# A change to a kernel

A Trainium2 kernel in raw Bass. Each change is traced through the code before it is run; then its result is given, and at the end why.

## The reference

~~~python
import numpy as np
import jax
import jax.numpy as jnp
def _softmax(x, axis=-1):
    return jax.nn.softmax(x, axis=axis)
def _gelu(x):
    return jax.nn.gelu(x, approximate=True)
def _silu(x):
    return jax.nn.silu(x)
def _sigmoid(x):
    return jax.nn.sigmoid(x)
def _layernorm(x, axis=-1, eps=1e-05):
    m = jnp.mean(x, axis=axis, keepdims=True)
    v = jnp.var(x, axis=axis, keepdims=True)
    return (x - m) / jnp.sqrt(v + eps)
def _scatter_add(tgt, idx, src, axis=0):
    return tgt.at[idx].add(src)
def _segment_sum(src, seg, n):
    return jax.ops.segment_sum(src, seg, n)
kernel_name = 'mk_macaron_d1_jaxref_r8_15e8fd'
def setup_inputs(seed: int=0):
    np.random.seed(seed)
    _w = jnp.asarray
    def _L0_attn_setup():
        import jax, jax.numpy as jnp
        import numpy as np
        D_MODEL = 128
        N_HEADS = 16
        WINDOW = 32
        SEQ = 512
        BATCH = 1
        NEG_INF = -1e+30
        key = jax.random.key(seed)
        ks = jax.random.split(key, 5)
        scale = 0.02
        inp = {'x': jax.random.normal(ks[0], (BATCH, SEQ, D_MODEL), jnp.float32)}
        for i, name in enumerate(['Wq', 'Wk', 'Wv', 'Wo']):
            inp[name] = jax.random.normal(ks[1 + i], (D_MODEL, D_MODEL), jnp.float32) * scale
        for name in ['bq', 'bk', 'bv', 'bo']:
            inp[name] = jnp.zeros((D_MODEL,), jnp.float32)
        return inp
    _L0_attn_in = _L0_attn_setup()
    def _L0_ffn_setup():
        import jax, jax.numpy as jnp
        import numpy as np
        D_MODEL = 128
        D_FF = 512
        NUM_EXPERTS = 8
        key = jax.random.key(seed)
        ks = jax.random.split(key, 8)
        scale_in = 1.0 / np.sqrt(D_MODEL)
        scale_ff = 1.0 / np.sqrt(D_FF)
        x = jax.random.normal(ks[0], (4, 256, D_MODEL), dtype=jnp.float32)
        gate_w = jax.random.uniform(ks[1], (NUM_EXPERTS, D_MODEL), jnp.float32, -scale_in, scale_in)
        gate_b = jax.random.uniform(ks[2], (NUM_EXPERTS,), jnp.float32, -scale_in, scale_in)
        expert_bias = jnp.zeros((NUM_EXPERTS,), dtype=jnp.float32)
        w1 = jax.random.uniform(ks[3], (NUM_EXPERTS, D_MODEL, D_FF), jnp.float32, -scale_in, scale_in)
        b1 = jax.random.uniform(ks[4], (NUM_EXPERTS, D_FF), jnp.float32, -scale_in, scale_in)
        w2 = jax.random.uniform(ks[5], (NUM_EXPERTS, D_FF, D_MODEL), jnp.float32, -scale_ff, scale_ff)
        b2 = jax.random.uniform(ks[6], (NUM_EXPERTS, D_MODEL), jnp.float32, -scale_ff, scale_ff)
        return {'x': x, 'gate_w': gate_w, 'gate_b': gate_b, 'expert_bias': expert_bias, 'w1': w1, 'b1': b1, 'w2': w2, 'b2': b2}
    _L0_ffn_in = _L0_ffn_setup()
    _d = {'L0_attn_x': _L0_attn_in['x'], 'L0_attn_Wq': _L0_attn_in['Wq'], 'L0_attn_bq': _L0_attn_in['bq'], 'L0_attn_Wk': _L0_attn_in['Wk'], 'L0_attn_bk': _L0_attn_in['bk'], 'L0_attn_Wv': _L0_attn_in['Wv'], 'L0_attn_bv': _L0_attn_in['bv'], 'L0_attn_Wo': _L0_attn_in['Wo'], 'L0_attn_bo': _L0_attn_in['bo'], 'L0_ffn_gate_w': _L0_ffn_in['gate_w'], 'L0_ffn_gate_b': _L0_ffn_in['gate_b'], 'L0_ffn_expert_bias': _L0_ffn_in['expert_bias'], 'L0_ffn_w1': _L0_ffn_in['w1'], 'L0_ffn_b1': _L0_ffn_in['b1'], 'L0_ffn_w2': _L0_ffn_in['w2'], 'L0_ffn_b2': _L0_ffn_in['b2']}
    _x0 = _d['L0_attn_x']
    _d['L0_attn_x'] = jax.random.normal(jax.random.fold_in(jax.random.key(seed), 1), (16, 256, 128), dtype=_x0.dtype)
    del _x0
    return _d
def reference(L0_attn_x, L0_attn_Wq, L0_attn_bq, L0_attn_Wk, L0_attn_bk, L0_attn_Wv, L0_attn_bv, L0_attn_Wo, L0_attn_bo, L0_ffn_gate_w, L0_ffn_gate_b, L0_ffn_expert_bias, L0_ffn_w1, L0_ffn_b1, L0_ffn_w2, L0_ffn_b2):
    def _L0_attn_ref(x, Wq, bq, Wk, bk, Wv, bv, Wo, bo):
        import jax, jax.numpy as jnp
        import numpy as np
        D_MODEL = 128
        N_HEADS = 16
        WINDOW = 32
        SEQ = 512
        BATCH = 1
        NEG_INF = -1e+30
        B, S, D = x.shape
        H = N_HEADS
        hd = D // H
        q = (x @ Wq + bq).reshape(B, S, H, hd).transpose(0, 2, 1, 3)
        k = (x @ Wk + bk).reshape(B, S, H, hd).transpose(0, 2, 1, 3)
        v = (x @ Wv + bv).reshape(B, S, H, hd).transpose(0, 2, 1, 3)
        scale = 1.0 / jnp.sqrt(jnp.asarray(hd, x.dtype))
        scores = jnp.einsum('bhqd,bhkd->bhqk', q, k) * scale
        i = jnp.arange(S)[:, None]
        j = jnp.arange(S)[None, :]
        allowed = (j <= i) & (i - j < WINDOW)
        scores = jnp.where(allowed, scores, NEG_INF)
        attn = jax.nn.softmax(scores, axis=-1)
        out = jnp.einsum('bhqk,bhkd->bhqd', attn, v)
        out = out.transpose(0, 2, 1, 3).reshape(B, S, D)
        return out @ Wo + bo
    def _L0_ffn_ref(x, gate_w, gate_b, expert_bias, w1, b1, w2, b2):
        import jax, jax.numpy as jnp
        import numpy as np
        D_MODEL = 128
        D_FF = 512
        NUM_EXPERTS = 8
        gate_logits = jnp.einsum('bsd,ed->bse', x, gate_w) + gate_b + expert_bias
        top_idx = jnp.argmax(gate_logits, axis=-1)
        out = jnp.zeros_like(x)
        for e in range(NUM_EXPERTS):
            mask = (top_idx == e)[..., None].astype(x.dtype)
            h = jax.nn.relu(jnp.einsum('bsd,df->bsf', x, w1[e]) + b1[e])
            y = jnp.einsum('bsf,fd->bsd', h, w2[e]) + b2[e]
            out = out + mask * y
        return out
    x = L0_attn_x
    x = x + 0.5 * _L0_ffn_ref(_layernorm(x, axis=-1), L0_ffn_gate_w, L0_ffn_gate_b, L0_ffn_expert_bias, L0_ffn_w1, L0_ffn_b1, L0_ffn_w2, L0_ffn_b2)
    x = x + _L0_attn_ref(_layernorm(x, axis=-1), L0_attn_Wq, L0_attn_bq, L0_attn_Wk, L0_attn_bk, L0_attn_Wv, L0_attn_bv, L0_attn_Wo, L0_attn_bo)
    x = x + 0.5 * _L0_ffn_ref(_layernorm(x, axis=-1), L0_ffn_gate_w, L0_ffn_gate_b, L0_ffn_expert_bias, L0_ffn_w1, L0_ffn_b1, L0_ffn_w2, L0_ffn_b2)
    return x
_drawn_inputs = setup_inputs
def setup_inputs(seed=0):
    import zlib
    import numpy as np
    out = dict(_drawn_inputs(seed))
    spreads = {'L0_attn_bq': (0.0, 0.8),
     'L0_attn_bk': (0.0, 0.8),
     'L0_attn_bv': (0.0, 0.301),
     'L0_attn_bo': (0.0, 0.1),
     'L0_ffn_expert_bias': (0.0, 0.1)}
    factors = {'L0_attn_Wq': 8.0, 'L0_attn_Wk': 8.0, 'L0_attn_Wv': 3.79}
    for name, (base, spread) in spreads.items():
        noise = np.random.default_rng([zlib.crc32(name.encode()), seed]).standard_normal(out[name].shape)
        drawn = base * np.exp(spread * noise) if base else spread * noise
        out[name] = jnp.asarray(drawn.astype(out[name].dtype))
    for name, factor in factors.items():
        out[name] = (out[name] * factor).astype(out[name].dtype)
    return out
~~~

## The kernel

This version passes the check below. Parts that the changes do not touch are left out, as marked.

~~~python
from contextlib import ExitStack
import numpy as np
import concourse.bass as bass
from concourse import mybir
F32 = mybir.dt.float32
BF16 = mybir.dt.bfloat16
I32 = mybir.dt.int32
ALU = mybir.AluOpType
ACT = mybir.ActivationFunctionType
AX = mybir.AxisListType
P = 128
BATCH, SEQ, D = 16, 256, 128
HEADS, HD, WINDOW = 16, 8, 32
EXPERTS, DFF = 8, 512
EPS = 1e-5
NEG = -1e30
TOKENS = BATCH * SEQ
TILES = TOKENS // P
HALF_TILES = TILES // 2
HALF_TOKENS = TOKENS // 2
GROUP = 4
GATES0 = TILES // GROUP
def gates(I):
    return (I + 1) * GATES0 // 2 if I < 2 else GATES0 + (I - 1) * BATCH // 2
FTILES = (HALF_TOKENS + EXPERTS * (P - 1)) // P
FLOOPS, FREST = divmod(FTILES, 4)
assert FREST == 3
EBITS = 3
EDIGITS = 24 // EBITS
EWORDS = -(-FTILES // EDIGITS)
FC = DFF // P
QB = 32
NQB = SEQ // QB
G4 = HEADS // 4
KPAD = QB + SEQ
VW = QB + 4
SCALE = float(HD) ** -0.5
AHEAD = 4
CONSTS = {}
_at = 0
for _name, _n in (("ident", P), ("mask", 2 * QB), ("mask_first", 2 * QB), ("head_col", 4),
                  ("before", P), ("rank_down", EXPERTS), ("tile_steps", HALF_TILES),
# ... lines 43 to 46 left out
N_CONSTS = _at
def constants():
    c = np.zeros((P, N_CONSTS), np.float32)
    def put(name, a):
        at, n = CONSTS[name]
        c[:, at:at + n] = np.broadcast_to(a, (P, n))
    p = np.arange(P)
    q, k = (p % QB)[:, None], np.arange(2 * QB)[None, :]
    allowed = np.where(k < QB, k > q, k - QB <= q)
    block = np.where(allowed, 0.0, NEG)
# ... lines 57 to 59 left out
    put("mask_first", no_previous)
    put("head_col", (p[:, None] // HD) % 4 == np.arange(4)[None, :])
    put("repeated", p[None, :] % QB == (p % QB)[:, None])
    put("previous", (p % QB)[:, None] > np.arange(QB)[None, :])
    put("quarter_col", (p // QB)[:, None] == np.arange(4)[None, :])
    put("before", p[:, None] < p[None, :])
    e = np.arange(EXPERTS)
    put("rank_down", (EXPERTS - e)[None, :])
    put("tile_steps", (P * np.arange(HALF_TILES))[None, :])
    put("earlier_expert", (e[None, :] < e[:, None]).reshape(1, -1))
    put("tile_number", np.arange(EWORDS * EDIGITS)[None, :])
    put("digit", (float(EXPERTS) ** np.arange(EDIGITS))[None, :])
    return c
ID_RUN = 4
def numbers():
    tile, p = np.arange(HALF_TILES + FTILES), np.arange(P)
    return np.repeat((tile[None, :] * P + p[:, None]).astype(np.int32), ID_RUN, axis=1)
def wait(eng, sem, value):
    if isinstance(value, int) and value <= 0:
        return
    eng.wait_ge(sem, value)
class Experts:
    def __init__(self, eng, name):
        self.eng = eng
        self.words = [eng.alloc_register(f"{name}_experts{w}") for w in range(EWORDS)]
        self.moved = eng.alloc_register(f"{name}_moved")
        self.spare = eng.alloc_register(f"{name}_spare")
    def load(self, table):
        for w, word in enumerate(self.words):
            self.eng.reg_load(word, table[0:1, w:w + 1])
    def next(self, k):
        e = (self.eng.snap(self.words[0]) // EXPERTS ** k) % EXPERTS
        return self.eng.snap(e, min_val=0, max_val=EXPERTS - 1)
    def move(self, n):
        bits = EBITS * n
        top = self.words[1:]
        self.take(self.moved, top[0], bits)
        for word, above in zip(top, top[1:] + [None]):
            self.eng.reg_alu(word, word, bits, ALU.logical_shift_right)
            if above is not None:
                self.take(self.spare, above, bits)
                self.eng.reg_alu(word, word, self.spare, ALU.add)
    def take(self, out, word, bits):
        self.eng.reg_alu(out, word, (1 << bits) - 1, ALU.bitwise_and)
        self.eng.reg_alu(out, out, EBITS * EDIGITS - bits, ALU.logical_shift_left)
    def passed(self, n):
        self.eng.reg_alu(self.words[0], self.words[0], EBITS * n, ALU.logical_shift_right)
        self.eng.reg_alu(self.words[0], self.words[0], self.moved, ALU.add)
class Chain:
    def __init__(self, eng, sem):
        self.eng, self.sem, self.base, self.k = eng, sem, 0, 0
    def then(self, ins):
        self.k += 1
        ins.then_inc(self.sem, 1)
        self.eng.wait_ge(self.sem, self.base + self.k)
    def enter(self, i, per):
        self.start, self.base, self.k, self.per = self.base + self.k, self.base + self.k + i * per, 0, per
    def leave(self, count):
        assert self.k == self.per, f"{self.k} steps in a loop's body"
        self.base, self.k = self.start + count * self.per, 0
def macaron(nc, x, Wq, bq, Wk, bk, Wv, bv, Wo, bo, gate_w, gate_b, expert_bias, w1, b1, w2, b2, consts, ids, out):
    with ExitStack() as ctx:
        def sb(name, shape, dt=F32):
            return ctx.enter_context(nc.sbuf_tensor(name, shape, dt))
        def sem(name):
            return ctx.enter_context(nc.semaphore(name))
        X = sb("X", [P, TILES, D])
        XN = sb("XN", [P, TILES, D])
        YG = sb("YG", [P, TILES, D])
# ... lines 129 to 132 left out
        WQ, WK, WV, WO = (sb(n, [P, D]) for n in ("WQ", "WK", "WV", "WO"))
        BQKV = sb("BQKV", [P, 3])
        BO = sb("BO", [P, D])
        GW = sb("GW", [P, EXPERTS])
        GB = sb("GB", [P, 2, EXPERTS])
        GBS = sb("GBS", [P, EXPERTS])
        C = sb("C", [P, N_CONSTS])
        def const(name):
            at, n = CONSTS[name]
            return C[:, at:at + n]
# ... lines 143 to 147 left out
        BQM = sb("BQM", [P, 4])
        GN = sb("GN", [P, 2, GROUP, D])
        GT = sb("GT", [P, 2, GROUP * D])
        L = sb("L", [P, TILES, EXPERTS])
# ... lines 152 to 178 left out
        hT = sb("hT", [P, 2, FC, P])
        ys = sb("ys", [P, 4, D])
        IDS = sb("IDS", [P, (HALF_TILES + FTILES) * ID_RUN], I32)
        token_of = sb("token_of", [P, FTILES, ID_RUN], I32)
        zeros = sb("zeros", [P, D])
        AN = sb("AN", [P, 2, 2, D])
        AT = sb("AT", [P, 2, SEQ])
        QH = sb("QH", [P, 2, NQB, 4 * QB])
        KS = sb("KS", [P, 2, KPAD])
        WVX = sb("WVX", [P, 4, 3, QB])
        VB = sb("VB", [P, 2, NQB * 2 * G4, VW])
        top = sb("top", [P, G4 * NQB])
        E = sb("E", [P, 2, G4 * NQB, QB])
        PT = sb("PT", [P, 2, G4 * NQB, QB])
        PU = sb("PU", [P, 2, G4 * NQB, QB])
        rden = sb("rden", [P, 2 * G4, 4])
        ON = sb("ON", [P, 2, D])
        OT = sb("OT", [P, SEQ])
        PS = ctx.enter_context(nc.psum_tensor("PS", [P, 8, 512], F32))
        BANK_ACT, BANK_DVE = 6, 7
        GATE_X_B, GATE_L_B = (BANK_ACT, 0), (BANK_DVE, 1)
        TURN_B, QK_B, V_B, O_B = 4, 5, 6, 7
        LOGITS_AT = 2 * G4 * VW
        XT_B, HA_B, HB_B, Y_B = (0, 1), (2, 3), (4, 5), (6, 7)
        xs_d = [nc.dram_tensor(f"sorted_x{h}", [FTILES * P, D], F32, kind="Internal").ap() for h in range(2)]
        ys_d = [nc.dram_tensor(f"sorted_y{h}", [FTILES * P, D], F32, kind="Internal").ap() for h in range(2)]
        ids_d = nc.dram_tensor("sorted_ids", [FTILES * P, ID_RUN], I32, kind="Internal").ap()
        y_d = nc.dram_tensor("y_by_token", [HALF_TOKENS + FTILES * P, D], F32, kind="Internal").ap()
# ... lines 207 to 250 left out
        token_of_loaded = sem("token_of_loaded")
        y_scattered = [sem(f"y_scattered{s}") for s in range(4)]
        y_back = [sem(f"y_back{q}") for q in range(4)]
        an_ready = sem("an_ready")
# ... lines 255 to 275 left out
        N_GATE, N_ATTENTION = 5, 7
        block = ctx.enter_context(nc.Block())
        def done(J):
            return AHEAD + J + 1
        def slot_free(J):
            return AHEAD + J - 1
        ID_SCATTERS = HALF_TILES // 4 * 16
        def transfers(I, s, slots, i):
            return (I * ((FTILES + slots - 1 - s) // slots) + i) * 16
        def store_out(eng, q):
            eng.wait_ge(dve_phase, 5 + q)
            o_t = out.rearrange("b s d -> (b s) d").rearrange("(t p) d -> p t d", p=P)
            eng.dma_start(o_t[:, 4 * q:4 * q + 4, :], X[:, 4 * q:4 * q + 4, :]).then_inc(out_stored, 16)
        @block.sync
        def _(sp):
            x_t = x.rearrange("b s d -> (b s) d").rearrange("(t p) d -> p t d", p=P)
            for q in range(4):
                tiles = slice(q * TILES // 4, (q + 1) * TILES // 4)
                sp.dma_start(X[:, tiles, :], x_t[:, tiles, :]).then_inc(x_loaded[q], 16)
            sp.wait_ge(w_gate, 16 * N_GATE)
            sp.wait_ge(zeros_ready, 1)
            for h in range(2):
                sp.dma_start(xs_d[h].rearrange("(j p) d -> p j d", p=P),
                             zeros[:].unsqueeze(1).broadcast_to([P, FTILES, D])).then_inc(pads_zeroed[h], 16)
            for dst, src in ((WQ, Wq), (WK, Wk), (WV, Wv), (WO, Wo), (BO, bo.partition_broadcast(P))):
                sp.dma_start(dst[:], src).then_inc(w_attention, 16)
            for c, b in ((1, bk), (2, bv)):
                sp.dma_start(BQKV[:, c:c + 1], b.rearrange("(p o) -> p o", o=1)).then_inc(w_attention, 16)
            sp.dma_start(IDS[:], ids).then_inc(ids_loaded, 16)
            sp.dma_start(W1[:], w1.rearrange("e d f -> d e f")).then_inc(w_ffn, 16)
            sp.dma_start(B1[:], b1).then_inc(w_ffn, 16)
            sp.dma_start(B2[:], b2.partition_broadcast(P)).then_inc(w_ffn, 16)
            sp.dma_start(W2[:], w2.rearrange("e (c p) n -> p e c n", p=P)).then_inc(w_ffn, 16)
            def load(I, j, s):
                sp.wait_ge(xt_full, done(I * FTILES + j - 4))
                sp.dma_start(xs[:, s, :], xs_d[I % 2][bass.ds(j * P, P), :]).then_inc(xs_loaded[s], 16)
            sp.wait_ge(ids_loaded, 16)
            sp.dma_start(ids_d.rearrange("(j p) w -> p j w", p=P),
                         IDS[:, HALF_TILES * ID_RUN:].rearrange("p (j w) -> p j w", w=ID_RUN)).then_inc(ids_filled, 16)
            def store(I, j, s):
                if I == 3:
                    return
                sp.wait_ge(y_ready, done(I * FTILES + j))
                sp.dma_start(ys_d[I % 2][bass.ds(j * P, P), :], ys[:, s, :]).then_inc(y_stored[s], 16)
            def begin_ffn(I):
                if I == 2:
                    for q in range(4):
                        sp.wait_ge(gathered[0][q], 64)
                if I == 3:
                    for s in range(4):
                        sp.wait_ge(y_scattered[s], ID_SCATTERS)
                    sp.dma_start(token_of[:], ids_d.rearrange("(j p) w -> p j w", p=P)).then_inc(token_of_loaded, 16)
                sp.wait_ge(scattered[I], 16 * HALF_TILES)
                sp.wait_ge(xt_full, done(I * FTILES - 1))
                for s in range(4):
                    load(I, s, s)
            def keep_normed():
                with sp.Fori(0, BATCH // 2) as i:
                    for s in range(2):
                        sp.wait_ge(gn_ready, i * 2 + (GATES0 + s + 1))
                        sp.dma_start(XN[:, bass.ds(i * 4 + 2 * s, 2), :], GN[:, s, 0:2]).then_inc(xn_copied[s], 16)
            begin_ffn(0)
            for I in range(4):
                with sp.Fori(0, FLOOPS - 1) as i:
                    for s in range(4):
                        load(I, i * 4 + 4 + s, s)
                        store(I, i * 4 + s, s)
                for j in range(FTILES - FREST - 4, FTILES):
                    if j + 4 < FTILES:
                        load(I, j + 4, j % 4)
                    if j == FTILES - 2 and I in (0, 2):
                        begin_ffn(I + 1)
                    store(I, j, j % 4)
                if I == 1:
                    keep_normed()
                    begin_ffn(2)
            for q in range(4):
                store_out(sp, q)
            for s in range(4):
                sp.wait_ge(y_scattered[s], ID_SCATTERS + transfers(1, s, 4, 0))
            for q in range(4):
                rows = slice(q * 4 * P, (q + 1) * 4 * P)
                sp.dma_start(YG[:, HALF_TILES + 4 * q:HALF_TILES + 4 * q + 4, :],
                             y_d[rows, :].rearrange("(t p) d -> p t d", p=P)).then_inc(y_back[q], 16)
            sp.wait_ge(out_stored, 16 * 8)
        @block.gpsimd
        def _(pool):
            pool.memset(zeros[:], 0.0).then_inc(zeros_ready, 1)
            chain = Chain(pool, pool_step)
            for s in range(2):
                pool.sem_inc(xn_copied[s], 16)
            pool.memset(ones_b[:], 1.0)
            pool.memset(eps[:], EPS)
            chain.then(pool.memset(minus_half[:], -0.5))
            pool.memset(VB[:], 0.0)
            pool.memset(KS[:], 0.0).then_inc(bufs_zeroed, 1)
            def spread(k, n):
                return range(HALF_TILES * k // n, HALF_TILES * (k + 1) // n)
            def scatter(I, tiles):
                pool.wait_ge(slots_ready, I + 1)
                if I < 2:
                    pool.wait_ge(gt_ready, AHEAD + gates(I))
                else:
                    for s in range(2):
                        pool.wait_ge(xn_copied[s], 16 + 64 * (I - 1))
                pool.wait_ge(pads_zeroed[I % 2], 16)
                for t in tiles:
                    pool.indirect_dma_start(
                        out=xs_d[I % 2], out_offset=bass.IndirectOffsetOnAxis(ap=slot[I][:, t:t + 1], axis=0),
                        in_=XN[:, (I % 2) * HALF_TILES + t, :], in_offset=None).then_inc(scattered[I], 16)
            def gather(I, tiles):
                for s in range(4):
                    pool.wait_ge(y_stored[s], 16 + transfers(I + 1, s, 4, 0))
                for t in tiles:
                    pool.indirect_dma_start(
                        out=YG[:, (I % 2) * HALF_TILES + t, :], out_offset=None, in_=ys_d[I % 2],
                        in_offset=bass.IndirectOffsetOnAxis(ap=slot[I][:, t:t + 1], axis=0)
                    ).then_inc(gathered[I][t // 4], 16)
            def rsqrt(first, n, norm):
                tiles = slice(first, first + n)
                pool.wait_ge(mv_ready, norm + 1)
                chain.then(pool.tensor_tensor(var_eps[:, tiles], mv[:, tiles, 1], eps[:, tiles], ALU.add))
                return pool.tensor_tensor(rstd[:, tiles], var_eps[:, tiles], minus_half[:, tiles], ALU.pow)
            def normalised(dst, b, k):
                pool.sem_inc(pool_waits, 1)
                chain.then(pool.tensor_tensor(dst, x_of(b), mv[:, k:k + 2, 0:1].broadcast_to([P, 2, D]), ALU.subtract))
                return pool.tensor_tensor(dst, dst, rstd[:, k:k + 2].unsqueeze(2).broadcast_to([P, 2, D]), ALU.mult)
            def x_of(b):
                return X[:, bass.ds(b * 2, 2), :]
            def add_ffn(b):
                pool.tensor_tensor(x_of(b), x_of(b), YG[:, bass.ds(b * 2, 2), :], ALU.add).then_inc(x_mid, 1)
            def mask_previous(b, s):
                pool.wait_ge(pt_ready, b + 1)
                wait(pool, pv_full, b - 1)
                pool.tensor_tensor(PU[:, s], PT[:, s], const("previous").unsqueeze(1).broadcast_to([P, G4 * NQB, QB]),
                                   ALU.mult).then_inc(pu_ready, 1)
            def step(b, s, have):
                if have(-1):
                    mask_previous(b - 1, 1 - s)
                if have(4) and not (isinstance(b, int) and b < 0):
                    add_ffn(b + 4)
                if not have(3) and not have(-3):
                    return
                o = 1 - s
                chain.then(rsqrt(4 * o, 4, b + (1 - FIRST_STEP)))
                if have(-3):
                    wait(pool, gx_full, GATES0 + b - 4 if have(-5) else 0)
                    wait(pool, xn_copied[o], b * 8 - (8 + 8 * o) if have(-5) else 0)
                    normalised(GN[:, o, 0:2], b - 3, 4 * o + 2).then_inc(gn_ready, 1)
                if have(3):
                    wait(pool, at_full, b + 2)
                    normalised(AN[:, o], b + 3, 4 * o).then_inc(an_ready, 1)
            for h in range(2):
                rsqrt(h * HALF_TILES, HALF_TILES, h).then_inc(rstd_ready, 1)
            for I in range(2):
                scatter(I, range(HALF_TILES))
            pool.wait_ge(w_attention, 16 * N_ATTENTION)
            pool.wait_ge(const_ready, 1)
            wv = WV[:].rearrange("p (g r j) -> p r g j", r=4, j=HD)
            for t, sign in enumerate((-1.0, 1.0, 1.0)):
                for r in range(4):
                    pool.tensor_scalar(WVX[:, r, t, :].rearrange("p (g j) -> p g j", j=HD), wv[:, r], sign, None, ALU.mult)
            chain.then(pool.tensor_copy(VB[:, :, :, QB:VW].rearrange("p s m h -> p (s m) h"),
                                        const("quarter_col").unsqueeze(1).broadcast_to([P, 2 * NQB * 2 * G4, 4])))
            pool.sem_inc(weights_turned, 1)
            gather(0, range(HALF_TILES))
            def before(b):
                for first, I in ((FIRST_STEP, 0), (LOOP[0], 1)):
                    if b == first:
                        for q in range(4):
                            pool.wait_ge(gathered[I][q], 64)
                if b == FIRST_STEP:
                    for first in range(-FIRST_STEP):
                        add_ffn(first)
            def after(b):
                if FFN_STEPS <= b < LOOP[0]:
                    gather(1, spread(b - FFN_STEPS, LOOP[0] - FFN_STEPS))
                if LOOP[1] <= b < BATCH:
                    scatter(2, spread(b - LOOP[1], BATCH - LOOP[1]))
            attention_schedule(pool, step, chain, STEPS_OF_POOL, before, after=after)
            scatter(3, range(HALF_TILES))
            pool.wait_ge(ids_filled, 16)
            for t in range(HALF_TILES):
                pool.indirect_dma_start(
                    out=ids_d, out_offset=bass.IndirectOffsetOnAxis(ap=slot[3][:, t:t + 1], axis=0),
                    in_=IDS[:, t * ID_RUN:(t + 1) * ID_RUN], in_offset=None).then_inc(y_scattered[t % 4], 16)
            pool.wait_ge(token_of_loaded, 16)
            for j in range(FTILES):
                pool.wait_ge(y_ready, done(3 * FTILES + j))
                pool.indirect_dma_start(
                    out=y_d, out_offset=bass.IndirectOffsetOnAxis(ap=token_of[:, j, 0:1], axis=0),
                    in_=ys[:, j % 4, :], in_offset=None).then_inc(y_scattered[j % 4], 16)
                if j < HALF_TILES:
                    gather(2, [j])
        @block.scalar
        def _(act):
            for dst, src in ((C[:], consts), (GW[:], gate_w), (GB[:, 0, :], gate_b.partition_broadcast(P)),
                             (GB[:, 1, :], expert_bias.partition_broadcast(P)),
                             (BQKV[:, 0:1], bq.rearrange("(p o) -> p o", o=1))):
                act.dma_start(dst, src).then_inc(w_gate, 16)
            e = Experts(act, "act")
            for c in (xt_ready, w2_ready, ha_ready, gt_ready):
                act.sem_inc(c, AHEAD)
            def gate_turned(G, s, tile, n, bank):
                act.wait_ge(gn_ready, G + 1)
                nc.scalar.copy(XN[:, bass.ds(tile, n), :], GN[:, s, 0:n, :])
                act.wait_ge(gx_full, G + 1)
                act.wait_ge(gl_full, AHEAD + G - 1)
                nc.scalar.copy(GT[:, s, 0:n * D], PS[:, bank, 0:n * D]).then_inc(gt_ready, 1)
            def ffn(I):
                def xte(j, s):
                    J = I * FTILES + j
                    act.wait_ge(xt_full, done(J))
                    act.wait_ge(hb_full, slot_free(J))
                    nc.scalar.copy(xT[:, s, :], PS[:, XT_B[s], 0:P]).then_inc(xt_ready, 1)
                def relu(j, s, expert):
                    act.wait_ge(ha_full, done(I * FTILES + j))
                    for c in range(FC // 2):
                        last = nc.scalar.activation(hT[:, s, c, :], PS[:, HA_B[s], c * P:(c + 1) * P], ACT.Relu,
                                                    bias=B1[:, bass.ds(expert, 1), c])
                    last.then_inc(ha_ready, 1)
                def place_w2(j, s, expert):
                    J = I * FTILES + j
                    act.wait_ge(y_full, slot_free(J))
                    nc.scalar.mul(w2s[:, s].rearrange("p c n -> p (c n)"),
                                  W2[:, bass.ds(expert, 1), :, :].rearrange("p o c n -> p (o c n)"),
                                  0.5).then_inc(w2_ready, 1)
                act.wait_ge(route_ready, I + 1)
                e.load(experts_of[I])
                xte(0, 0)
                xte(1, 1)
                place_w2(0, 0, e.next(0))
                relu(0, 0, e.next(0))
                with act.Fori(0, FLOOPS) as i:
                    for k in range(4):
                        j, s = i * 4 + k, k % 2
                        xte(j + 2, s)
                        relu(j + 1, 1 - s, e.next(k + 1))
                        place_w2(j + 1, 1 - s, e.next(k + 1))
                        if k == 1:
                            e.move(4)
                    e.passed(4)
                j = FLOOPS * 4
                xte(j + 2, 0)
                place_w2(j + 1, 1, e.next(1))
                relu(j + 1, 1, e.next(1))
                place_w2(j + 2, 0, e.next(2))
                relu(j + 2, 0, e.next(2))
                act.sem_inc(act_phase, 1)
            def at_copy(b, s):
                act.wait_ge(at_full, b + 1)
                wait(act, v_full, b - 1)
                nc.scalar.copy(AT[:, s, :], PS[:, TURN_B, 0:SEQ]).then_inc(at_ready, 1)
            def qk_copy(b, s):
                act.wait_ge(qk_full, b + 1)
                wait(act, s_full, b - 1)
                for h in range(4):
                    nc.scalar.activation(QH[:, s, :, h * QB:(h + 1) * QB],
                                         PS[:, QK_B, 0:SEQ].rearrange("p (k q) -> p k q", q=QB), ACT.Identity,
                                         bias=BQM[:, h:h + 1], scale=const("head_col")[:, h:h + 1])
                nc.scalar.activation(KS[:, s, QB:KPAD], PS[:, QK_B, SEQ:2 * SEQ], ACT.Identity,
                                     bias=BQKV[:, 1:2]).then_inc(qk_ready, 1)
            def copy_previous(b, s):
                act.wait_ge(s_full, b + 1)
                wait(act, pt_ready, b - 1)
                nc.scalar.copy(E[:, s], PS[:, 0:G4, :].rearrange("p g (m w k) -> p (g m) w k", w=2, k=QB)[:, :, 0, :]
                               ).then_inc(s_half, 1)
            def exp(b, s):
                act.wait_ge(s_ready, b + 1)
                e2 = E[:, s].rearrange("p m k -> p (m k)")
                nc.scalar.activation(e2, e2, ACT.Exp, scale=SCALE).then_inc(e_ready, 1)
            def gate_copy(b, s, beside):
                act.wait_ge(gx_full, GATES0 + b + 1)
                if beside:
                    act.wait_ge(ot_full, b + 3)
                act.wait_ge(gl_full, AHEAD + GATES0 + b - 1)
                nc.scalar.copy(GT[:, s, 0:2 * D], PS[:, TURN_B, SEQ:2 * SEQ]).then_inc(gt_ready, 1)
            def ot_bias(b):
                act.wait_ge(ot_full, b + 1)
                wait(act, o_full, b)
                nc.scalar.activation(OT[:], PS[:, TURN_B, 0:SEQ], ACT.Identity, bias=BQKV[:, 2:3]).then_inc(ot_ready, 1)
            def values(b, s):
                act.wait_ge(v_full, b + 1)
                wait(act, pv_full, b - 1)
                for r in range(4):
                    rows = slice(32 * r, 32 * r + 32)
                    last = nc.scalar.copy(VB[rows, s, :, r * HD:(r + 1) * HD],
                                          PS[rows, V_B, :].rearrange("p (m j) -> p m j", j=HD))
                last.then_inc(v_ready, 1)
            def step(b, s, have):
                if have(2):
                    at_copy(b + 2, s)
                if have(0):
                    values(b, s)
                if have(1):
                    copy_previous(b + 1, 1 - s)
                if have(0):
                    exp(b, s)
                if have(2):
                    qk_copy(b + 2, s)
                if have(-3):
                    gate_copy(b - 3, 1 - s, have(-1))
                if have(-1):
                    ot_bias(b - 1)
            act.wait_ge(const_ready, 1)
            act.wait_ge(bufs_zeroed, 1)
            for G in range(GATES0):
                gate_turned(G, G % 2, G * GROUP, GROUP, GATE_X_B[G % 2])
            act.wait_ge(w_ffn, 64)
            nc.scalar.mul(B2[:], B2[:], 0.5).then_inc(b2_halved, 1)
            act.sem_inc(act_phase, 1)
            ffn(0)
            ffn(1)
            act.wait_ge(w_attention, 16 * N_ATTENTION)
            act.wait_ge(weights_turned, 1)
            attention_schedule(act, step)
            act.sem_inc(act_phase, 1)
            ffn(2)
            ffn(3)
            for q in range(4, 8):
                store_out(act, q)
        @block.vector
        def _(dve):
            chain = Chain(dve, dve_step)
            e = Experts(dve, "dve")
            for c in (w1_ready, hb_ready, y_ready, gl_done):
                dve.sem_inc(c, AHEAD)
            for s in range(4):
                dve.sem_inc(y_stored[s], 16)
            def prepare_constants():
                def repeated(name, n):
                    return const(name).unsqueeze(1).broadcast_to([P, n, 2 * QB])
                def blocks(mask, at, n):
                    return mask[:, at * 2 * QB:(at + n) * 2 * QB].rearrange("p (m k) -> p m k", k=2 * QB)
                dve.wait_ge(w_gate, 16 * N_GATE)
                nc.vector.tensor_copy(repeated_b[:], const("repeated"))
                nc.vector.tensor_copy(before_b[:], const("before"))
                nc.vector.tensor_tensor(GBS[:], GB[:, 0, :], GB[:, 1, :], ALU.add)
                nc.vector.tensor_copy(blocks(mask_b, 0, 1), repeated("mask_first", 1))
                nc.vector.tensor_copy(blocks(mask_b, 1, NQB - 1), repeated("mask", NQB - 1))
                nc.vector.tensor_scalar(BQM[:], const("head_col"), BQKV[:, 0:1], None,
                                        ALU.mult).then_inc(const_ready, 1)
            def statistics(k, n):
                dve.sem_inc(norm_waits, 1)
                for t in range(k, k + n):
                    last = nc.vector.bn_aggr(mv[:, t, :], stats[:, t, :])
                return last
            def tile_statistics(tile, k):
                return nc.vector.bn_stats(stats[:, k, :], X[:, bass.ds(tile, 1), :].rearrange("p o d -> p (o d)"))
            def half_statistics(h):
                for t in range(HALF_TILES):
                    tile = h * HALF_TILES + t
                    if tile % (TILES // 4) == 0:
                        dve.wait_ge(x_loaded[tile // (TILES // 4)], 16)
                        dve.sem_inc(norm_waits, 1)
                    last = nc.vector.bn_stats(stats[:, tile, :], X[:, tile, :])
                chain.then(last)
                statistics(h * HALF_TILES, HALF_TILES).then_inc(mv_ready, 1)
            def gate_norm(G):
                dve.wait_ge(gt_ready, AHEAD + G - 1)
                for t in range(GROUP):
                    tile = G * GROUP + t
                    last = nc.vector.tensor_scalar(GN[:, G % 2, t, :], X[:, tile, :], mv[:, tile, 0:1],
                                                   rstd[:, tile:tile + 1], ALU.subtract, ALU.mult)
                last.then_inc(gn_ready, 1)
            def gate_logits(G, tile, n, bank, at=2 * D):
                dve.wait_ge(gl_full, AHEAD + G + 1)
                nc.vector.tensor_tensor(
                    L[:, bass.ds(tile, n), :], PS[:, bank, at:at + n * EXPERTS].rearrange("p (t e) -> p t e", t=n),
                    GBS[:].unsqueeze(1).broadcast_to([P, n, EXPERTS]), ALU.add).then_inc(gl_done, 1)
            def route(I, meanwhile=lambda: None):
                shape = [P, HALF_TILES, EXPERTS]
                logits = L[:, (I % 2) * HALF_TILES:(I % 2 + 1) * HALF_TILES, :]
                dve.wait_ge(gl_done, AHEAD + gates(I))
                chain.then(nc.vector.tensor_reduce(r_max[:], logits, AX.X, ALU.max))
                chain.then(nc.vector.tensor_tensor(r_a[:], logits, r_max[:].unsqueeze(2).broadcast_to(shape),
                                                   ALU.is_ge))
# ... lines 653 to 660 left out
                chain.then(nc.vector.tensor_tensor(
                    r_steps[:], r_cnt[:].unsqueeze(2).broadcast_to([P, EXPERTS, HALF_TILES]),
                    const("tile_steps").unsqueeze(1).broadcast_to([P, EXPERTS, HALF_TILES]), ALU.is_gt))
                chain.then(nc.vector.tensor_reduce(r_tiles[:], r_steps[:], AX.X, ALU.add))
                chain.then(nc.vector.tensor_tensor(
                    r_pre[:], r_tiles[:].unsqueeze(1).broadcast_to([P, EXPERTS, EXPERTS]),
                    const("earlier_expert").rearrange("p (e f) -> p e f", e=EXPERTS), ALU.mult))
                chain.then(nc.vector.tensor_reduce(r_first[:], r_pre[:], AX.X, ALU.add))
                chain.then(nc.vector.scalar_tensor_tensor(
                    out=r_a[:], in0=r_first[:].unsqueeze(1).broadcast_to(shape), scalar=float(P),
                    in1=PS[:, BANK_DVE, 0:P].rearrange("p (t e) -> p t e", e=EXPERTS), op0=ALU.mult, op1=ALU.add))
                chain.then(nc.vector.tensor_tensor(r_b[:], r_a[:], onehot[:], ALU.mult))
                chain.then(nc.vector.tensor_reduce(r_slot[:], r_b[:], AX.X, ALU.add))
                nc.vector.tensor_copy(slot[I][:], r_slot[:]).then_inc(slots_ready, 1)
                chain.then(nc.vector.tensor_tensor(r_end[:], r_first[:], r_tiles[:], ALU.add))
                chain.then(nc.vector.tensor_tensor(
                    r_ge[:], const("tile_number").unsqueeze(2).broadcast_to([P, EWORDS * EDIGITS, EXPERTS]),
                    r_end[:].unsqueeze(1).broadcast_to([P, EWORDS * EDIGITS, EXPERTS]), ALU.is_ge))
                chain.then(nc.vector.tensor_reduce(r_et[:], r_ge[:], AX.X, ALU.add))
                chain.then(nc.vector.tensor_scalar(r_et[:], r_et[:], float(EXPERTS - 1), None, ALU.min))
                chain.then(nc.vector.tensor_tensor(
                    r_digits[:], r_et[:].rearrange("p (w k) -> p w k", k=EDIGITS),
                    const("digit").unsqueeze(1).broadcast_to([P, EWORDS, EDIGITS]), ALU.mult))
                chain.then(nc.vector.tensor_reduce(r_words[:], r_digits[:], AX.X, ALU.add))
                nc.vector.tensor_copy(experts_of[I][:], r_words[:]).then_inc(route_ready, 1)
            def place_w1(s, expert):
                nc.vector.tensor_copy(w1s[:, s, :], W1[:, bass.ds(expert, 1), :].rearrange("p o f -> p (o f)")
                                      ).then_inc(w1_ready, 1)
            def begin_ffn(I):
                dve.wait_ge(w_ffn, 64)
                dve.wait_ge(route_ready, I + 1)
                e.load(experts_of[I])
                place_w1(0, e.next(0))
                place_w1(1, e.next(1))
            def ffn(I, before_last=lambda: None):
                def relu(j, s, expert):
                    dve.wait_ge(hb_full, done(I * FTILES + j))
                    for c in range(FC // 2, FC):
                        k = c - FC // 2
                        last = nc.vector.tensor_scalar(hT[:, s, c, :], PS[:, HB_B[s], k * P:(k + 1) * P],
                                                       B1[:, bass.ds(expert, 1), c], 0.0, ALU.add, ALU.max)
                    last.then_inc(hb_ready, 1)
                def add_b2(j, s, i, expert):
                    J = I * FTILES + j
                    dve.wait_ge(y_full, done(J))
                    if I < 3:
                        dve.wait_ge(y_stored[s], 16 + transfers(I, s, 4, i))
                    else:
                        dve.wait_ge(y_scattered[s], ID_SCATTERS + 16 * i)
                    nc.vector.tensor_tensor(ys[:, s, :], PS[:, Y_B[s % 2], 0:D],
                                            B2[:, bass.ds(expert, 1), :].rearrange("p o f -> p (o f)"),
                                            ALU.add).then_inc(y_ready, 1)
                relu(0, 0, e.next(0))
                with dve.Fori(0, FLOOPS) as i:
# ... lines 715 to 730 left out
            def add_ffn(tile, n):
                xt = X[:, tile:tile + n, :]
                return nc.vector.tensor_tensor(xt, xt, YG[:, tile:tile + n, :], ALU.add)
            def pack(b, s):
                sc = PS[:, 0:G4, :].rearrange("p g (m w k) -> p (g m) w k", w=2, k=QB)
                dve.wait_ge(s_half, b + 1)
                nc.vector.tensor_tensor(E[:, s], E[:, s], sc[:, :, 1, :], ALU.max).then_inc(s_read, 1)
            def subtract_max(b, s):
                dve.wait_ge(s_read, b + 1)
                dve.sem_inc(norm_waits, 1)
                chain.then(nc.vector.tensor_reduce(top[:], E[:, s], AX.X, ALU.max))
                nc.vector.tensor_tensor(E[:, s], E[:, s], top[:].unsqueeze(2).broadcast_to([P, G4 * NQB, QB]),
                                        ALU.subtract).then_inc(s_ready, 1)
            def turn(b, s):
                dve.wait_ge(e_ready, b + 1)
                wait(dve, pv_full, b - 1)
                nc.vector.transpose(PT[:, s], E[:, s]).then_inc(pt_ready, 1)
            def normalise(b):
                sums = PS[:, O_B, 0:2 * G4 * VW].rearrange("p (m w) -> p m w", w=VW)
                dve.wait_ge(pv_full, b + 1)
                chain.then(nc.vector.reciprocal(rden[:], sums[:, :, QB:VW]))
                wait(dve, ot_full, b)
                nc.vector.tensor_tensor(ON[:].rearrange("p u (g h j) -> p (u g) h j", g=G4, j=HD),
                                        sums[:, :, 0:QB].rearrange("p m (h j) -> p m h j", j=HD),
                                        rden[:].unsqueeze(3).broadcast_to([P, 2 * G4, 4, HD]),
                                        ALU.mult).then_inc(on_ready, 1)
            def residual(b):
                dve.wait_ge(o_full, b + 1)
                xt = X[:, bass.ds(b * 2, 2), :]
                nc.vector.tensor_tensor(xt, xt, PS[:, O_B, 0:2 * D].rearrange("p (t n) -> p t n", t=2),
                                        ALU.add).then_inc(o_read, 1)
            def step(b, s, have):
                if have(0):
# ... lines 764 to 796 left out
            def ffn_ahead(I):
                def ahead():
                    dve.sem_inc(dve_phase, 1)
                    begin_ffn(I)
                return ahead
            for h in range(2):
# ... lines 803 to 806 left out
                for G in range(first, end):
# ... lines 808 to 810 left out
                    gate_logits(G, G * GROUP, GROUP, GATE_L_B[G % 2])
                route(h, ffn_ahead(0) if h == 1 else lambda: None)
            dve.wait_ge(b2_halved, 1)
            ffn(0)
            begin_ffn(1)
            def first_norms():
                for b in range(FIRST_STEP, FFN_STEPS):
                    straight_step(step, b)
            ffn(1, first_norms)
            dve.sem_inc(dve_phase, 1)
            def after_loop():
                route(2)
                dve.sem_inc(dve_phase, 1)
# ... lines 824 to 829 left out
            def first_half():
                for q in range(4):
                    dve.wait_ge(gathered[2][q], 64)
                    add_ffn(4 * q, 4).then_inc(dve_phase, 1)
# ... lines 834 to 838 left out
        def _(pe):
            for c in (xt_full, ha_full, hb_full, y_full, gl_full):
                pe.sem_inc(c, AHEAD)
            def mm(*a, **k):
                return nc.tensor.matmul(*a, skip_group_check=True, **k)
            def gate_turn(G, s, n, bank, at=0):
                pe.wait_ge(gn_ready, G + 1)
                for t in range(n):
                    last = nc.tensor.transpose(PS[:, bank, at + t * P:at + (t + 1) * P], GN[:, s, t, :], ident)
                last.then_inc(gx_full, 1)
            def gate_mm(G, s, n, bank, at=2 * D):
                pe.wait_ge(gt_ready, AHEAD + G + 1)
                for t in range(n):
                    last = mm(PS[:, bank, at + t * EXPERTS:at + (t + 1) * EXPERTS], GT[:, s, t * P:(t + 1) * P],
                              GW[:], start=True, stop=True)
                last.then_inc(gl_full, 1)
            def route(I):
                pe.wait_ge(oh_ready, I + 1)
                pe.wait_ge(gl_done, AHEAD + gates(I))
                oh = onehot[:].rearrange("p t e -> p (t e)")
                mm(PS[:, BANK_DVE, 0:P], before_b[:], oh, start=True, stop=False)
                for k in range(1, HALF_TILES):
                    mm(PS[:, BANK_DVE, k * EXPERTS:P], ones_b[:], oh[:, 0:P - k * EXPERTS], start=False, stop=False)
                for k in range(HALF_TILES):
                    last = mm(PS[:, BANK_DVE, P:P + EXPERTS], ones_b[:], oh[:, k * EXPERTS:(k + 1) * EXPERTS],
                              start=False, stop=(k == HALF_TILES - 1))
                last.then_inc(rank_full, 1)
            def ffn(I):
                def turn_x(j, s, i):
                    pe.wait_ge(xs_loaded[s], 16 + transfers(I, s, 4, i))
                    nc.tensor.transpose(PS[:, XT_B[s % 2], 0:P], xs[:, s, :], ident).then_inc(xt_full, 1)
                def up(j, s):
                    J = I * FTILES + j
                    pe.wait_ge(xt_ready, done(J))
                    pe.wait_ge(w1_ready, done(J))
                    for bank, full, half in ((HA_B[s], ha_full, 0), (HB_B[s], hb_full, FC // 2)):
                        for c in range(FC // 2):
                            f = (half + c) * P
                            last = mm(PS[:, bank, c * P:(c + 1) * P], w1s[:, s, f:f + P], xT[:, s, :],
                                      start=True, stop=True)
                        last.then_inc(full, 1)
                def down(j, s):
                    J = I * FTILES + j
                    pe.wait_ge(w2_ready, done(J))
                    pe.wait_ge(ha_ready, done(J))
                    pe.wait_ge(hb_ready, done(J))
                    for c in range(FC):
                        last = mm(PS[:, Y_B[s], 0:D], hT[:, s, c, :], w2s[:, s, c, :],
                                  start=(c == 0), stop=(c == FC - 1))
                    last.then_inc(y_full, 1)
# ... lines 889 to 904 left out
            def turn_a(b, s):
                pe.wait_ge(an_ready, b + 1)
                for t in range(2):
                    last = nc.tensor.transpose(PS[:, TURN_B, t * P:(t + 1) * P], AN[:, s, t, :], ident)
                last.then_inc(at_full, 1)
            def project_qk(b, s):
                pe.wait_ge(at_ready, b + 1)
                mm(PS[:, QK_B, 0:SEQ], WQ[:], AT[:, s, :], start=True, stop=True)
                mm(PS[:, QK_B, SEQ:2 * SEQ], WK[:], AT[:, s, :], start=True, stop=True).then_inc(qk_full, 1)
            def project_v(b, s):
                for k in range(NQB):
                    n = 3 if k + 1 < NQB else 2
                    for r in range(4):
                        last = mm(PS[32 * r:32 * r + 32, V_B, 2 * k * QB:(2 * k + n) * QB],
                                  AT[:, s, k * QB:(k + 1) * QB], WVX[:, r, 0:n, :].rearrange("p t c -> p (t c)"),
                                  start=(k == 0), stop=True)
                last.then_inc(v_full, 1)
            def scores(b, s):
                pe.wait_ge(qk_ready, b + 1)
                wait(pe, s_read, b)
                for g in range(G4):
                    r = slice(32 * g, 32 * g + 32)
                    mm(PS[:, g, :], repeated_b[r, :], mask_b[r, :], start=True, stop=False)
                for k in range(NQB):
                    for g in range(G4):
                        r = slice(32 * g, 32 * g + 32)
                        last = mm(PS[:, g, 2 * k * QB:2 * (k + 1) * QB], QH[r, s, k, :],
                                  KS[r, s, k * QB:(k + 2) * QB], start=False, stop=True)
                last.then_inc(s_full, 1)
            def weigh(b, s):
# ... lines 935 to 937 left out
                for u in range(2):
                    for g in range(G4):
# ... lines 940 to 944 left out
                        for c in range(4):
                            k = 4 * u + c
                            if k:
                                last = mm(PS[32 * c:32 * c + 32, O_B, at:at + QB], PU[:, s, g * NQB + k, :],
                                          VB[:, s, 2 * k * G4 + g, 0:QB], start=False, stop=True)
                last.then_inc(pv_full, 1)
            def turn_o(b):
                pe.wait_ge(on_ready, b + 1)
                for t in range(2):
                    last = nc.tensor.transpose(PS[:, TURN_B, t * P:(t + 1) * P], ON[:, t, :], ident)
                last.then_inc(ot_full, 1)
            def project_o(b):
                pe.wait_ge(ot_ready, b + 1)
                for t in range(2):
                    mm(PS[:, O_B, t * D:(t + 1) * D], ident[:, 0:1].broadcast_to([P, P]), BO[:], start=True, stop=False)
                    last = mm(PS[:, O_B, t * D:(t + 1) * D], OT[:, t * P:(t + 1) * P], WO[:],
                              start=False, stop=True)
                last.then_inc(o_full, 1)
            def step(b, s, have):
# ... lines 964 to 1025 left out
            def after_loop():
                route(2)
                pe.wait_ge(dve_phase, 3)
# ... lines 1029 to 1037 left out
FIRST_STEP, LAST_STEP = -4, BATCH + 4
LOOP = (4, BATCH - 4)
FFN_STEPS = -1
def straight_step(step, b):
    step(b, b % 2, lambda k: 0 <= b + k < BATCH)
def attention_schedule(eng, step, chain=None, steps=0, before=lambda b: None, after_loop=lambda: None,
                       after=lambda b: None, first=FIRST_STEP):
    def straight(b):
        before(b)
        straight_step(step, b)
        after(b)
# ... lines 1049 to 1062 left out
STEPS_OF_DVE = 3
STEPS_OF_POOL = 4
_INS = ["L0_attn_x", "L0_attn_Wq", "L0_attn_bq", "L0_attn_Wk", "L0_attn_bk", "L0_attn_Wv", "L0_attn_bv",
        "L0_attn_Wo", "L0_attn_bo", "L0_ffn_gate_w", "L0_ffn_gate_b", "L0_ffn_expert_bias", "L0_ffn_w1",
        "L0_ffn_b1", "L0_ffn_w2", "L0_ffn_b2"]
def kernel(**inputs):
    import concourse.bacc as bacc
    from concourse.bass_utils import run_bass_kernel_spmd
    nc = bacc.Bacc("TRN2", target_bir_lowering=False, num_devices=1)
    arrays, args = {}, []
    for name, a in [(n, inputs[n]) for n in _INS] + [("constants", constants()), ("numbers", numbers())]:
# ... lines 1074 to 1080 left out
        args.append(nc.dram_tensor(f"in_{name}", a.shape, mybir.dt.from_np(a.dtype), kind="ExternalInput").ap())
    args.append(nc.dram_tensor("out_x", (BATCH, SEQ, D), F32, kind="ExternalOutput").ap())
# ... lines 1083 to 1086 left out
~~~

## The check

Each version is built for the chip and then run in the instruction-level simulator with its race detector on. The run must end, and the outputs must be finite and agree with the reference within bounds. A version can fail by a data race, a semaphore race, a deadlock, NaN or inf, wrong values, a read of memory that it has not written, or a refusal by the build. The simulator fills memory that was never written with NaN and refuses most reads of bytes that still belong to an earlier tile.

## Change 1, to the kernel above

~~~diff
--- before.py
+++ after.py
@@ -464,7 +464,7 @@
                 pool.wait_ge(y_ready, done(3 * FTILES + j))
                 pool.indirect_dma_start(
                     out=y_d, out_offset=bass.IndirectOffsetOnAxis(ap=token_of[:, j, 0:1], axis=0),
-                    in_=ys[:, j % 4, :], in_offset=None).then_inc(y_scattered[j % 4], 16)
+                    in_=ys[:, j % 4, :], in_offset=None, bounds_check=HALF_TOKENS - 1, oob_is_err=False).then_inc(y_scattered[j % 4], 16)
                 if j < HALF_TILES:
                     gather(2, [j])
         @block.scalar
~~~

### Trace

1. The diff has one hunk, in the `block.gpsimd` program, in the loop `for j in range(FTILES)` that scatters the last FFN's results. The `pool.indirect_dma_start` with `out=y_d` gains `bounds_check=HALF_TOKENS - 1, oob_is_err=False`. It touches the DRAM tensor `y_d`, the index column `token_of[:, j, 0:1]`, the source `ys[:, j % 4, :]` and the semaphores `y_scattered[0..3]`. No shape, offset or wait is altered.

2. Constants. `TOKENS` = 16*256 = 4096, `HALF_TOKENS` = 2048, `HALF_TILES` = 16. `FTILES` = (2048 + 8*127)//128 = 3064//128 = 23, and 23 = 5*4 + 3 agrees with `FREST == 3`. `y_d` has 2048 + 23*128 = 4992 rows of 128 floats. The new limit is 2047.

3. Which indices reach the DMA? `numbers()` gives tile*128 + p, for tiles 0..38, each repeated 4 times. The SP program fills `ids_d` from `IDS[:, HALF_TILES * ID_RUN:]`, so row j*128+p starts as (16+j)*128+p: from 2048 at j=0, p=0 to 38*128+127 = 4991 at the last. Pool then scatters `IDS[:, t * ID_RUN:(t + 1) * ID_RUN]`, values t*128+p in 0..2047, to rows `slot[3][:, t:t+1]`. Occupied slots therefore hold 0..2047 and pads hold 2048..4991.

4. Could the limit drop a real token? The largest real id is 15*128+127 = 2047, equal to the limit. If the limit is the largest permitted index, 2047 is kept and 2048 is the first one dropped. If it were exclusive, row 2047 would be lost and the readback would find it unwritten. The Trainium skill does not say which. The argument's value, the row count minus one, fits an inclusive limit; the printed lines show no other use of it. This remains a small risk, as does whether the limit is compared in rows: `axis=0` gives row indices, and a comparison after scaling by 128 would drop nearly everything.

5. Does anyone read the rows now skipped? The only printed read of `y_d` is `y_d[rows, :]` with `rows = slice(q * 4 * P, (q + 1) * 4 * P)`. For q=0 that is 0..511, for q=3 it is 1536..2047. Rows 2048..4991 are never read, so leaving them unwritten puts no NaN on the path. Rows 0..2047 each get a write, since each of the 2048 tokens owns one slot, and ids stay unique within a DMA.

6. Are pads out of range treated as a failure? Pads exist: 23*128 - 2048 = 896 rows carry ids above 2047. `oob_is_err=False` asks for these to be skipped instead of reported. A whole tile can be pads when the experts use fewer than 23 tiles, so j=22 may move no row at all.

7. Do the counts survive skipped rows? `.then_inc(y_scattered[j % 4], 16)` is still attached to each DMA. The Trainium skill's DMA page says that on SWDGE all 16 engines post their +1 whatever the transfer shape, though it does not treat skipped rows specifically. The id scatters give 16/4*16 = 64 = `ID_SCATTERS` per semaphore. The row scatters number 6, 6, 6, 5 for s = 0..3. The final SP waits are 64 + ((23+3-s)//4)*16 = 160, 160, 160, 144, exactly met. An all-pad j=22 must still add its 16 to `y_scattered[2]`, which belongs to the completion and not to a row.

8. Is reuse of `ys` still ordered? Vector waits `y_scattered[s] >= ID_SCATTERS + 16 * i` before writing `ys[:, s, :]` in I=3. First trip i=0 needs 64; j=4 has i=1, needing 80, posted after scatter j=0; the last use of slot 2, j=22, i=5, needs 144, after j=18. A shorter transfer only ends earlier, with the same increment. The source is guarded by `pool.wait_ge(y_ready, done(3 * FTILES + j))`, unchanged, and `token_of` by `token_of_loaded >= 16`.

9. Neighbours on the Pool queue: `gather(2, [j])` follows for j < 16 and reads `ys_d[0]` into `YG` tiles 0..15. `y_d` is not involved, so no order between them depended on the pad writes. The DMA neither casts nor accumulates; fp32 goes to fp32 with an int32 index on the GpSimd queue, the engine the Trainium skill gives for indirect DMA.

10. Weighing: `ffn` and others are partly left out, but the slot and id lines are printed. The riskiest new access is the write for id 2047, right at the limit; `y_d[rows, :]`, stopping at row 2047, makes the skipped rows dead. The remaining doubt is the limit's convention. The forecast is that the version would pass.

Verdict before the run: it passes the check (chance of passing: 92 in 100).

### Result

The version passed the check.

## Why change 1 passed

A near version produced NaN or inf:

~~~text
NonfiniteError: y_by_token has 65536 nan elements, 100%
~~~

From that version to this one:

~~~diff
--- before.py
+++ after.py
@@ -465,5 +465,5 @@
                 pool.indirect_dma_start(
                     out=y_d, out_offset=bass.IndirectOffsetOnAxis(ap=token_of[:, j, 0:1], axis=0),
-                    in_=ys[:, j % 4, :], in_offset=None, compute_op=ALU.add).then_inc(y_scattered[j % 4], 16)
+                    in_=ys[:, j % 4, :], in_offset=None, bounds_check=HALF_TOKENS - 1, oob_is_err=False).then_inc(y_scattered[j % 4], 16)
                 if j < HALF_TILES:
                     gather(2, [j])
~~~

The pads are the weak point. `token_of` holds ids 0..2047 for tokens and 2048..4991 for the 23*128 - 2048 = 896 pads, and `bounds_check=HALF_TOKENS - 1` with `oob_is_err=False` drops the pads. That is harmless because `y_d[rows, :]` reads only rows 0..2047. Each of those rows is named by one token's slot and is written plainly by this DMA, and the limit keeps id 2047. `.then_inc(y_scattered[j % 4], 16)` is still met for every j, so the final waits of 160, 160, 160 and 144 end. The deciding rule comes from the code: every row that is read back must be written, and no row that is skipped may be read.

The near version had `compute_op=ALU.add` in the same statement. No printed line writes `y_d` before this scatter, and the skill's DMA page says an accumulate reads its destination and writes it later. The sum therefore starts from NaN fill and stays NaN. The message counts 65536 elements of `y_by_token`, which is 512*128, the size of one readback quarter; the readback is the likely place of the report. Without `compute_op` the rows are overwritten, so the fill never enters.

The trace in hindsight. The forecast was right. Step 5 decided it, with step 7 for the counts. The numbers recount: 3064//128 = 23, 4992 rows, 896 pads, 6, 6, 6 and 5 scatters per semaphore, and 144 before the last use of slot 2. Step 4 guessed at the limit's convention. The result settles it for the simulator: an exclusive limit would leave row 2047 as NaN, and a limit compared after scaling would drop most rows. Step 7's assumption that a scatter with skipped rows still adds 16 also held there; on a chip it was not run. Step 8's tail trips rest on left-out lines of `ffn`.

To carry over. When a bounds check is added to an indirect scatter, compare the largest index that must land with the limit, confirm that no later read covers a skipped row, and confirm that the waits still get full increments. If the scatter accumulates instead, look for a write that initialises its destination first.
